# Cross-attention layer followed by a shared and routed expert feed-forward

A Trainium2 kernel in raw Bass, and a series of changes to it. Each change is traced through the code, then its result is given.

Stage one loads `x` into `y` and `ctx_4096` octet by octet, normalises and transposes tokens, and projects them to keys and values, which go to DRAM scratch. Most matmuls run as `three_pass` over high and low halves: the scalar engine makes the high half, the vector engine the low half, the tensor engine multiplies. Stage two runs the attention softmax and adds the gated result into `y`; `route` picks experts and scatters normalised rows into slots; `experts` runs the slots, gathers their rows back and adds them with the shared expert into `y`, which SP stores. Each engine has its own instruction stream, and semaphores with cumulative counts order the streams, many buffers having two copies chosen by parity.

## The inputs

The reference program's inputs, by name, type and shape:

~~~text
x: float32 [32, 64, 512]
ctx_4096: float32 [32, 64, 512]
g_xattn: float32 [1]
g_ffn: float32 [1]
L0_xattn_Wq: float32 [512, 4096]
L0_xattn_Wk: float32 [512, 512]
L0_xattn_Wv: float32 [512, 512]
L0_xattn_Wo: float32 [4096, 512]
L0_ffn_router_w: float32 [512, 16]
L0_ffn_router_b: float32 [16]
L0_ffn_router_bias: float32 [16]
L0_ffn_ew1: float32 [16, 512, 128]
L0_ffn_eb1: float32 [16, 128]
L0_ffn_ew2: float32 [16, 512, 128]
L0_ffn_eb2: float32 [16, 128]
L0_ffn_ew3: float32 [16, 128, 512]
L0_ffn_eb3: float32 [16, 512]
L0_ffn_sw1: float32 [512, 256]
L0_ffn_sb1: float32 [256]
L0_ffn_sw2: float32 [512, 256]
L0_ffn_sb2: float32 [256]
L0_ffn_sw3: float32 [256, 512]
L0_ffn_sb3: float32 [512]
~~~

## The kernel

This version passes the check below. Parts that the changes do not touch are left out, as marked.

~~~python
from contextlib import ExitStack
import numpy as np
import concourse.bass as bass
import concourse.mybir as mybir
from concourse.alu_op_type import AluOpType as ALU
ACT = mybir.ActivationFunctionType
AX = mybir.AxisListType
F32 = mybir.dt.float32
F32R = mybir.dt.float32r
P = 128
BATCH = 32
SQ = 64
SC = 64
D = 512
C = D // P
DH = 128
NKV = 4
HG = 8
T = BATCH * SQ
TILES = T // P
OCTETS = T // 512
QUADS = T // 256
QB = 4
KEYS = SQ + SC
E = 16
GROUPS = 4
INTER = 128
EPS = 1e-5
SCALE = DH ** -0.5
LOWEST = -3.0e38
class Buffers:
    def __init__(self, nc, stack):
        self.nc, self.stack = nc, stack
    def sb(self, name, shape, dt=F32):
        return self.stack.enter_context(self.nc.sbuf_tensor(name, shape, dt))
    def ps(self, name, shape, dt=F32):
        return self.stack.enter_context(self.nc.psum_tensor(name, shape, dt))
    def sem(self, name):
        return self.stack.enter_context(self.nc.semaphore(name))
def f32(ap):
    return ap.bitcast(F32)
def first(i):
    return isinstance(i, int) and i == 0
def three_pass(pe, out, w_hi, w_lo, x_hi, x_lo, first, last):
    pe.matmul(out, w_hi, x_hi, start=first, stop=False)
    pe.matmul(out, w_lo, x_hi, start=False, stop=False)
    return pe.matmul(out, w_hi, x_lo, start=False, stop=last)
def stage_one(nc, a, common, scratch):
    y, ident, ones_r = common["y"], common["ident"], common["ones_r"]
    gain_attn, gain_ffn = common["gain_attn"], common["gain_ffn"]
    with ExitStack() as stack:
# ... lines 52 to 90 left out
        out_hi_made = b.sem("out_hi_made")
        out_lo_made = b.sem("out_lo_made")
        k_stored = [b.sem(f"k_stored{i}") for i in range(2)]
        v_stored = [b.sem(f"v_stored{i}") for i in range(2)]
        x_stored = b.sem("x_stored")
        x_v = a["x"].rearrange("b s d -> (b s) d").rearrange("(o i p) d -> o p i d", i=4, p=P)
        ctx_v = a["ctx_4096"].rearrange("b s d -> (b s) d").rearrange("(o i p) d -> o p i d", i=4, p=P)
        UNITS = 8
        JOBS = 16
        block = stack.enter_context(nc.Block())
        @block.sync
        def _(sp):
            sp.dma_start(ctx_raw[:], ctx_v[0]).then_inc(ctx_in, 16)
            sp.dma_start(y[:, 0:4, :], x_v[0]).then_inc(x_in, 16)
            sp.dma_start(kv_raw[:, 0], a["L0_xattn_Wv"].rearrange("(c p) n -> p c n", p=P)).then_inc(kv_in, 16)
            sp.wait_ge(kv_in, 16)
            sp.dma_start(kv_raw[:, 1], a["L0_xattn_Wk"].rearrange("(c p) n -> p c n", p=P)).then_inc(kv_in, 16)
            for o in range(1, OCTETS):
                sp.wait_ge(x_in, 16 * o)
                sp.dma_start(y[:, 4 * o:4 * o + 4, :], x_v[o]).then_inc(x_in, 16)
            def octet(o, more):
                for u in range(UNITS):
                    src, i = u % 2, u // 2
                    if u == 7:
                        if more:
                            sp.wait_ge(transposed, UNITS * o + 7)
                            sp.dma_start(ctx_raw[:], ctx_v[o + 1]).then_inc(ctx_in, 16)
                    sp.wait_ge(out_lo_made, JOBS * o + u + 1)
                    for bb in range(2):
                        batch = (i % 2) * 2 + bb
                        dst = scratch["v"][:, 2 * o + i // 2, src * 64:src * 64 + 64, batch]
                        sp.dma_start(dst.rearrange("g t h d -> t g (h d)"),
                                     f32(v_out[u % 2][64 * bb:64 * bb + 64]).rearrange("t g h d -> t g (h d)")
                                     ).then_inc(v_stored[u % 2], 16)
                for half in range(2):
                    for s, tok in enumerate((tok_hi, tok_lo)):
                        sp.dma_start(scratch["x"][2 * o + half, :, s],
                                     f32(tok[:, 1, :, 256 * half:256 * half + 256])).then_inc(x_stored, 16)
                for g in range(NKV):
                    sp.wait_ge(out_lo_made, JOBS * o + UNITS + 2 * g + 2)
                    sp.dma_start(scratch["k"][g, bass.ds(2 * o, 2)].rearrange("q p n -> p q n"),
                                 f32(k_out[g % 2][:]).rearrange("p q h b k -> p q (h b k)")
                                 ).then_inc(k_stored[g % 2], 16)
            with sp.Fori(0, OCTETS - 1) as o:
                octet(o, True)
            octet(OCTETS - 1, False)
            for i in range(2):
                sp.wait_ge(k_stored[i], 16 * OCTETS * NKV // 2)
                sp.wait_ge(v_stored[i], 16 * OCTETS * UNITS)
            sp.wait_ge(x_stored, 16 * 4 * OCTETS)
        @block.gpsimd
        def _(pool):
            pool.memset(ident[:], 0.0).then_inc(consts_made, 1)
            pool.memset(ones[:], 1.0).then_inc(consts_made, 1)
            pool.memset(eps[:], EPS).then_inc(consts_made, 1)
            pool.wait_ge(consts_made, 3)
            pool.affine_select(out=ident[:], in_=ident[:], compare_op=ALU.not_equal, fill=1.0, base=0,
                               pattern=[[-1, P]], channel_multiplier=1).then_inc(consts_made, 1)
            for i, name in enumerate(("g_xattn", "g_ffn")):
                src = a[name].rearrange("(a b) -> a b", a=1).to_broadcast([P, 1])
                pool.dma_start(gates[:, i:i + 1], src).then_inc(gates_in, 16)
        @block.scalar
        def _(act):
            def std_of(lo, hi):
                act.wait_ge(meanvar_made, hi)
                act.activation(std[:, lo:hi], mean_var[:, lo:hi, 1], ACT.Sqrt, bias=eps[:]).then_inc(std_made, 1)
            act.wait_ge(consts_made, 4)
            act.wait_ge(gates_in, 32)
            act.activation(gain_attn[:], gates[:, 0:1], ACT.Tanh).then_inc(gains_made, 1)
            act.activation(gain_ffn[:], gates[:, 1:2], ACT.Tanh).then_inc(gains_made, 1)
            act.activation(ones_r[:], ones[:], ACT.Copy).then_inc(ones_copied, 1)
            std_of(0, 4)
            for i, hi in enumerate((wv_hi, wk_hi)):
                act.wait_ge(kv_in, 16 * (i + 1))
                act.activation(hi[:], kv_raw[:, i], ACT.Copy).then_inc(kv_hi_made, 1)
            def octet(o):
                def tok(u):
                    src, i = u % 2, u // 2
                    act.wait_ge(transposed, UNITS * o + u + 1)
                    if u == 0 and not first(o):
                        act.wait_ge(x_stored, 64 * o)
                    act.activation(tok_hi[:, src, :, i * P:(i + 1) * P], ps_t[u % 2][:],
                                   ACT.Copy).then_inc(tok_hi_made, 1)
                def v_job(u):
                    act.wait_ge(projected, JOBS * o + u + 1)
                    if not (first(o) and u < 2):
                        act.wait_ge(v_stored[u % 2], 32 * (4 * o + u // 2))
                    act.activation(v_out[u % 2][:, :, 0, :], ps_a[u % 2][:].rearrange("p (g d) -> p g d", g=NKV),
                                   ACT.Copy).then_inc(out_hi_made, 1)
                tok(0)
                for u in range(1, UNITS):
                    tok(u)
                    v_job(u - 1)
                v_job(UNITS - 1)
                if first(o):
                    std_of(4, TILES)
                for g in range(NKV):
                    for src in range(2):
                        job = UNITS + 2 * g + src
                        act.wait_ge(projected, JOBS * o + job + 1)
                        if src == 0 and not (first(o) and g < 2):
                            act.wait_ge(k_stored[g % 2], 16 * (2 * o + g // 2))
                        act.activation(k_out[g % 2][:, :, 0, :, 64 * src:64 * src + 64],
                                       ps_a[job % 2][:].rearrange("p (q b t) -> p q b t", q=2, b=QB),
                                       ACT.Copy).then_inc(out_hi_made, 1)
            octet(0)
            with act.Fori(1, OCTETS) as o:
                octet(o)
        @block.vector
        def _(dve):
            def stats_of(lo, hi):
                for n in range(lo, hi):
                    dve.bn_stats(stats[:, n, :], y[:, n, :]).then_inc(stats_made, 1)
                for n in range(lo, hi):
                    dve.wait_ge(stats_made, n + 1)
                    dve.bn_aggr(mean_var[:, n, :], stats[:, n, :]).then_inc(meanvar_made, 1)
            def rstd_of(lo, hi, count):
                dve.wait_ge(std_made, count)
                dve.reciprocal(rstd[:, lo:hi], std[:, lo:hi]).then_inc(rstd_made, 1)
            dve.wait_ge(x_in, 16)
            stats_of(0, 4)
            rstd_of(0, 4, 1)
            dve.wait_ge(rstd_made, 1)
            def normalise(o, i):
                if not (first(o) and i < 2):
                    dve.wait_ge(transposed, UNITS * o + 2 * i - 2)
                n = 4 * o + i
                n = slice(n, n + 1) if first(o) else bass.ds(n, 1)
                dve.tensor_scalar(normed[i % 2][:], y[:, n, :].squeeze(1), mean_var[:, n, 0],
                                  rstd[:, n], ALU.subtract, ALU.mult).then_inc(normed_made, 1)
            def octet(o):
                def tok_low(u):
                    src, i = u % 2, u // 2
                    dve.wait_ge(tok_hi_made, UNITS * o + u + 1)
                    dve.tensor_tensor(tok_lo[:, src, :, i * P:(i + 1) * P], ps_t[u % 2][:],
                                      f32(tok_hi[:, src, :, i * P:(i + 1) * P]),
                                      ALU.subtract).then_inc(tok_lo_made, 1)
                def v_low(u):
                    dve.wait_ge(out_hi_made, JOBS * o + u + 1)
                    dve.tensor_tensor(v_out[u % 2][:, :, 1, :], ps_a[u % 2][:].rearrange("p (g d) -> p g d", g=NKV),
                                      f32(v_out[u % 2][:, :, 0, :]), ALU.subtract).then_inc(out_lo_made, 1)
                normalise(o, 0)
                normalise(o, 1)
                tok_low(0)
                if first(o):
                    dve.wait_ge(kv_hi_made, 1)
                    dve.tensor_tensor(wv_lo[:], kv_raw[:, 0], f32(wv_hi[:]), ALU.subtract).then_inc(kv_lo_made, 1)
                for u in range(1, UNITS):
                    tok_low(u)
                    if u in (1, 3):
                        normalise(o, 2 + u // 2)
                    v_low(u - 1)
                    if first(o) and u < 7:
                        if u % 2:
                            dve.wait_ge(x_in, 16 * (u // 2 + 2))
                        stats_of(2 + 2 * u, 4 + 2 * u)
                v_low(UNITS - 1)
                if first(o):
                    dve.wait_ge(kv_hi_made, 2)
                    dve.tensor_tensor(wk_lo[:], kv_raw[:, 1], f32(wk_hi[:]), ALU.subtract).then_inc(kv_lo_made, 1)
                if first(o):
                    rstd_of(4, TILES, 2)
                    dve.wait_ge(rstd_made, 2)
                for g in range(NKV):
                    for src in range(2):
                        job = UNITS + 2 * g + src
                        keys = slice(64 * src, 64 * src + 64)
                        dve.wait_ge(out_hi_made, JOBS * o + job + 1)
                        for q in range(2):
                            last = dve.tensor_tensor(
                                k_out[g % 2][:, q, 1, :, keys],
                                ps_a[job % 2][:, 256 * q:256 * q + 256].rearrange("p (b t) -> p b t", b=QB),
                                f32(k_out[g % 2][:, q, 0, :, keys]), ALU.subtract)
                        last.then_inc(out_lo_made, 1)
# ... lines 265 to 268 left out
        def _(pe):
            pe.wait_ge(consts_made, 4)
            def octet(o):
                def transposes(u):
                    src, i = u % 2, u // 2
                    if u == 0:
                        pe.wait_ge(ctx_in, 16 * (o + 1))
                    if src == 1:
                        pe.wait_ge(normed_made, 4 * o + i + 1)
                    if not (first(o) and u < 2):
                        pe.wait_ge(tok_lo_made, UNITS * o + u - 1)
                    tile = normed[i % 2] if src else ctx_raw[:, i, :]
                    for c in range(C):
                        last = pe.transpose(ps_t[u % 2][:, c, :], tile[:, c * P:(c + 1) * P], ident[:])
                    last.then_inc(transposed, 1)
                def free_ps_a(job):
                    if not (first(o) and job < 2):
                        pe.wait_ge(out_lo_made, JOBS * o + job - 1)
                def v_job(u):
                    src, i = u % 2, u // 2
                    if first(o) and u == 0:
                        pe.wait_ge(kv_lo_made, 1)
                    pe.wait_ge(tok_lo_made, UNITS * o + u + 1)
                    free_ps_a(u)
                    for c in range(C):
                        t = slice(i * P, (i + 1) * P)
                        last = three_pass(pe, ps_a[u % 2][:], tok_hi[:, src, c, t], tok_lo[:, src, c, t],
                                          wv_hi[:, c, :], wv_lo[:, c, :], c == 0, c == C - 1)
                    last.then_inc(projected, 1)
                transposes(0)
                for u in range(1, UNITS):
                    transposes(u)
                    v_job(u - 1)
                v_job(UNITS - 1)
                if first(o):
                    pe.wait_ge(kv_lo_made, 2)
                for g in range(NKV):
                    for src in range(2):
                        job = UNITS + 2 * g + src
                        free_ps_a(job)
                        for c in range(C):
                            n = slice(g * DH, (g + 1) * DH)
                            last = three_pass(pe, ps_a[job % 2][:], wk_hi[:, c, n], wk_lo[:, c, n],
                                              tok_hi[:, src, c, :], tok_lo[:, src, c, :], c == 0, c == C - 1)
                        last.then_inc(projected, 1)
            octet(0)
            with pe.Fori(1, OCTETS) as o:
                octet(o)
# ... lines 317 to 326 left out
STEPS = NKV * BATCH
# ... lines 328 to 343 left out
def stage_two(nc, a, common, scratch):
    y, ones_r, gain = common["y"], common["ones_r"], common["gain_attn"]
    with ExitStack() as stack:
# ... lines 347 to 404 left out
        PIECES = 8
# ... lines 406 to 418 left out
        PER_OCTET = scratch["slots_x"].shape[0] // (STEPS // 8 * P)
# ... lines 420 to 422 left out
        def _(sp):
# ... lines 424 to 428 left out
            def load_xt(quad_in_head, parity):
                sp.dma_start(f32(xt[parity][:]), scratch["x"][quad_in_head]).then_inc(xt_in[parity], 16)
            def load_kt(g, quad_in_head, parity):
                sp.dma_start(f32(kt[parity][:]).rearrange("p h b k -> p (h b k)"),
                             scratch["k"][g, quad_in_head]).then_inc(kt_in[parity], 16)
            def load_vt(g, quad_in_head, parity):
                sp.dma_start(f32(vt[parity][:]), scratch["v"][g, quad_in_head]).then_inc(vt_in[parity], 16)
            for i in range(PIECES):
                load_piece(0, i)
# ... lines 438 to 443 left out
            def octet(t, o, g):
                for half in range(2):
                    q = 2 * t + half
                    if isinstance(t, int) and q == QUADS * NKV - 1:
                        break
                    wraps = isinstance(o, int) and o == 3 and half == 1
                    next_quad = 0 if wraps else 2 * o + half + 1
                    head = g - 1 if isinstance(o, int) and o == 3 and not wraps else g
                    after = (2 * o + half + 2) % 8 if isinstance(o, int) else 2 * o + half + 2
                    if not (isinstance(t, int) and q + 2 >= QUADS * NKV):
                        sp.wait_ge(queries, 4 * q + 4)
                        load_xt(after, half)
                    if not first(q):
                        sp.wait_ge(scored, 4 * q)
                    load_kt(head, next_quad, 1 - half)
                    if not first(q):
                        sp.wait_ge(weighted, 4 * q)
                    load_vt(head, next_quad, 1 - half)
                    if half == 0 and isinstance(o, int) and o == 3 and not isinstance(t, int):
                        for i in range(4):
                            load_piece(g, i)
                    if half == 1 and isinstance(o, int) and o == 3 and not isinstance(t, int):
                        load_piece(g, 4)
                        load_piece(g, 5)
                    if half == 0 and isinstance(o, int) and o == 0 and not isinstance(t, int):
                        load_piece(g, 6)
                        load_piece(g, 7)
                if first(t):
                    sp.wait_ge(col_made, 2)
                sp.dma_start(slots_v[t], zeros[:].to_broadcast([P, PER_OCTET, D])).then_inc(cleared, 16)
# ... lines 474 to 476 left out
        def _(pool):
            def step(m, parity):
                pool.wait_ge(scores_copied, m + 1)
                if not (isinstance(m, int) and m < 2):
                    pool.wait_ge(shifted, m - 1)
                    pool.tensor_tensor(turn[:], ones_col[:], ones_col[:], ALU.add)
                pool.partition_all_reduce(s_max[parity][:], s_sb[parity][:], KEYS,
                                          bass.bass_isa.ReduceOp.max).then_inc(max_made, 1)
            pool.memset(ones_col[:], 1.0).then_inc(col_made, 1)
            pool.memset(zeros[:], 0.0).then_inc(col_made, 1)
            pool.wait_ge(col_made, 2)
            step(0, 0)
            step(1, 1)
            with pool.Fori(1, STEPS // 2) as i:
                step(2 * i, 0)
                step(2 * i + 1, 1)
        @block.scalar
        def _(act):
            def split_piece(g, i):
                act.wait_ge(raw_in[i % 2], 16 * (4 * g + i // 2 + 1))
                if not first(g):
                    if i < 4:
                        act.wait_ge(queries, 32 * g - 4 + i + 1)
                    else:
                        act.wait_ge(halves, 32 * g - 1 + (i - 4) // 2)
                act.activation(piece_of(wq_hi, wo_hi, i), piece_raw(i), ACT.Copy).then_inc(w_hi_made, 1)
            def query_hi(quad, quad_parity, p):
                act.wait_ge(queries, 4 * quad + p + 1)
                if p == 0 and not (isinstance(quad, int) and quad < 2):
                    act.wait_ge(scored, 4 * quad - 4)
                act.activation(q_hi[quad_parity][:, 2 * p:2 * p + 2, :],
                               ps_q[p % 2][:].rearrange("p (h t) -> p h t", h=2),
                               ACT.Copy).then_inc(q_hi_made, 1)
            def step(s, o, g):
                m, j = s.m, s.j
# ... lines 512 to 518 left out
                if s.scores:
                    act.wait_ge(scored, m + 1)
                    if s.at_least(2):
                        act.wait_ge(p_lo_made, m - 1)
                    act.activation(s_sb[j % 2][:], ps_s[j % 2][:], ACT.Copy).then_inc(scores_copied, 1)
                if s.pv:
                    act.wait_ge(o_made, m - 1)
# ... lines 526 to 528 left out
                    act.activation(o_hi[1 - s.pair_parity][:, :, token], o_sb[:],
                                   ACT.Copy).then_inc(o_hi_made, 1)
                if s.query:
                    query_hi(s.quad, (1 + j // 4) % 2, j % 4)
# ... lines 533 to 543 left out
        def _(dve):
            def split_piece(g, i):
                dve.wait_ge(w_hi_made, PIECES * g + i + 1)
                dve.tensor_tensor(piece_of(wq_lo, wo_lo, i), piece_raw(i), f32(piece_of(wq_hi, wo_hi, i)),
                                  ALU.subtract).then_inc(w_lo_made, 1)
            def query_lo(quad, quad_parity, p):
                dve.wait_ge(q_hi_made, 4 * quad + p + 1)
                dve.tensor_tensor(q_lo[quad_parity][:, 2 * p:2 * p + 2, :],
                                  ps_q[p % 2][:].rearrange("p (h t) -> p h t", h=2),
                                  f32(q_hi[quad_parity][:, 2 * p:2 * p + 2, :]),
                                  ALU.subtract).then_inc(q_lo_made, 1)
            def add_pair(s, tile):
                dve.wait_ge(halves, s.m - 4)
                dve.scalar_tensor_tensor(out=y[:, tile, :], in0=ps_y[:], scalar=gain[:], in1=y[:, tile, :],
                                         op0=ALU.mult, op1=ALU.add).then_inc(added, 1)
            def step(s, o, g):
# ... lines 560 to 563 left out
                if s.exp:
                    r = (j + 1) % 2
                    dve.wait_ge(max_made, m)
                    dve.tensor_tensor(s_sb[r][:], s_sb[r][:], s_max[r][:], ALU.subtract).then_inc(shifted, 1)
                if s.pv:
                    dve.wait_ge(summed, m - 1)
# ... lines 570 to 576 left out
                if s.exp:
                    dve.wait_ge(exp_made, m)
                    dve.tensor_tensor(p_lo[r][:], s_sb[r][:], f32(p_hi[r][:]), ALU.subtract).then_inc(p_lo_made, 1)
                if s.pv:
                    dve.wait_ge(rsum_rows_made, m - 1)
# ... lines 582 to 586 left out
                    dve.tensor_tensor(o_lo[1 - s.pair_parity][:, :, token], o_sb[:],
                                      f32(o_hi[1 - s.pair_parity][:, :, token]), ALU.subtract).then_inc(o_lo_made, 1)
                if s.query:
                    query_lo(s.quad, (1 + j // 4) % 2, j % 4)
# ... lines 591 to 602 left out
        def _(pe):
# ... lines 604 to 611 left out
            def step(s, o, g):
                t, m, j = s.t, s.m, s.j
                last_octet = isinstance(o, int) and o == 3
                if s.pv:
# ... lines 616 to 622 left out
                    pe.matmul(ps_sum[:], ones_r[:], p_hi[r][:], start=True, stop=False)
                    pe.matmul(ps_sum[:], ones_r[:], p_lo[r][:], start=False, stop=True).then_inc(summed, 1)
                    if s.at_least(4):
                        pe.wait_ge(o_made, m - 3)
# ... lines 627 to 670 left out
SLOT = 256
SLOTS = (2 * T + E * (SLOT - 1)) // SLOT
ROOM = -(-SLOTS // 2) * 2
# ... lines 674 to 717 left out
    def dve_h(self, dve, o):
        r = o % 2
        if o >= 2:
            dve.wait_ge(self.h_lo_made, o - 1)
        dve.wait_ge(self.silu_made, o + 1)
        dve.scalar_tensor_tensor(out=self.h_sb[r], in0=self.ps_up[2 * r + 1][:],
                                 scalar=self.moe["shared_bias"][:, 1, self.half:self.half + 1],
                                 in1=self.silu[r], op0=ALU.add, op1=ALU.mult).then_inc(self.h_made, 1)
        dve.wait_ge(self.h_hi_made, o + 1)
        dve.tensor_tensor(self.h_lo[r][:], self.h_sb[r], f32(self.h_hi[r][:]),
                          ALU.subtract).then_inc(self.h_lo_made, 1)
    def dve_add(self, dve, o, gain, combined=None):
        for i in range(4):
            dve.wait_ge(self.down_done, 4 * o + i + 1)
            n = 4 * o + i
            if combined is not None:
                dve.wait_ge(combined, 2 * n + 2)
            dve.scalar_tensor_tensor(out=self.y[:, n, :], in0=self.ps_down[i][:], scalar=gain[:],
                                     in1=self.y[:, n, :], op0=ALU.mult, op1=ALU.add).then_inc(self.y_added, 1)
# ... lines 737 to 773 left out
def route(nc, a, common, scratch, moe):
    y, ident, gain, ones_r = common["y"], common["ident"], common["gain_ffn"], common["ones_r"]
    x_hi, x_lo = moe["x_hi"], moe["x_lo"]
    with ExitStack() as stack:
# ... lines 778 to 882 left out
        SMALL = 16 * len(small)
# ... lines 884 to 887 left out
        def _(sp):
            for dst, src in small:
                sp.dma_start(dst, src).then_inc(small_in, 16)
            shared.load(sp, a)
        @block.gpsimd
        def _(pool):
            def iota(dst, step, base=0, per_partition=0):
                pool.iota(dst, pattern=[[step, dst.shape[1]]], base=base, channel_multiplier=per_partition,
                          allow_small_or_imprecise_dtypes=True).then_inc(consts_made, 1)
            pool.memset(eps[:], EPS).then_inc(consts_made, 1)
            iota(order[:], -1, base=E)
            iota(thresholds[:], SLOT)
            iota(slot_numbers[:], 1)
            iota(partition[:], 1, per_partition=1)
            pool.memset(earlier[:], 1.0).then_inc(consts_made, 1)
            pool.memset(before[:], 1.0).then_inc(consts_made, 1)
            pool.wait_ge(consts_made, 7)
            pool.affine_select(out=earlier[:], in_=earlier[:], compare_op=ALU.is_gt, fill=0.0, base=0,
                               pattern=[[1, P]], channel_multiplier=-1).then_inc(consts_made, 1)
            pool.affine_select(out=before[:], in_=before[:], compare_op=ALU.is_gt, fill=0.0, base=0,
                               pattern=[[1, E], [-1, E]], channel_multiplier=0).then_inc(consts_made, 1)
            pool.wait_ge(rows_made, 1)
            for n in range(TILES):
                for i in range(2):
                    pool.indirect_dma_start(
                        out=scratch["slots_x"],
                        out_offset=bass.IndirectOffsetOnAxis(ap=moe["rows"][:, i, n:n + 1], axis=0),
                        in_=normed[:, n, :], in_offset=None).then_inc(scattered, 16)
            pool.wait_ge(scattered, 16 * 2 * TILES)
        @block.scalar
        def _(act):
            act.wait_ge(small_in, SMALL)
            for hi, _, raw in splits:
                act.activation(hi[:], raw[:], ACT.Copy).then_inc(small_hi_made, 1)
            act.wait_ge(consts_made, 9)
            act.activation(earlier_r[:], earlier[:], ACT.Copy).then_inc(small_hi_made, 1)
            def x_high(n):
                act.wait_ge(transposed, n + 1)
                act.activation(x_hi[:, :, n * P:(n + 1) * P], ps_t[n % 2], ACT.Copy).then_inc(x_hi_made, 1)
            def std_of(o):
                act.wait_ge(meanvar_made, 4 * o + 4)
                tiles = slice(4 * o, 4 * o + 4)
                act.activation(std[:, tiles], mean_var[:, tiles, 1], ACT.Sqrt, bias=eps[:]).then_inc(std_made, 1)
            def copy_logits(o):
                act.wait_ge(logits_t_done, o + 1)
                if o >= 2:
                    act.wait_ge(logits_turned, o - 1)
                act.activation(logits_t[:, o % 2], ps_l, ACT.Identity, bias=rb[:]).then_inc(logits_t_copied, 1)
            std_of(0)
            std_of(1)
            for n in range(TILES):
                x_high(n)
                if n % 4 == 1 and n > 4:
                    copy_logits(n // 4 - 1)
                if n % 4 == 0 and 2 <= n // 4 + 1 < OCTETS:
                    std_of(n // 4 + 1)
            copy_logits(OCTETS - 1)
            shared.act_split(act)
            act.wait_ge(logits_shifted, 1)
            act.activation(probs[:], marks[:], ACT.Exp).then_inc(exp_made, 1)
            shared.act_job(act, 0)
            for i in range(4):
                act.wait_ge(gates_turned, i + 1)
                if i >= 2:
                    act.wait_ge(b3_done, 4 * (i - 1))
                act.activation(gates_hi[i % 2][:], ps_g[i % 2][0:E + 1, :], ACT.Copy).then_inc(gates_hi_made, 1)
            for o in range(1, OCTETS):
                shared.act_job(act, o)
        @block.vector
        def _(dve):
            def stats_of(lo, hi):
                for n in range(lo, hi):
                    dve.bn_stats(stats[:, n, :], y[:, n, :]).then_inc(stats_made, 1)
                for n in range(lo, hi):
                    dve.wait_ge(stats_made, n + 1)
                    dve.bn_aggr(mean_var[:, n, :], stats[:, n, :]).then_inc(meanvar_made, 1)
            def normalise(n):
                dve.tensor_scalar(normed[:, n, :], y[:, n, :], mean_var[:, n, 0:1], rstd[:, n:n + 1],
                                  ALU.subtract, ALU.mult).then_inc(normed_made, 1)
            def x_low(n):
                dve.wait_ge(x_hi_made, n + 1)
                tokens = slice(n * P, (n + 1) * P)
                dve.tensor_tensor(x_lo[:, :, tokens], ps_t[n % 2], f32(x_hi[:, :, tokens]),
                                  ALU.subtract).then_inc(x_lo_made, 1)
            stats_of(0, 4)
            dve.wait_ge(bias_turned, 1)
            dve.tensor_copy(moe["shared_bias"][:].rearrange("p i s -> p (i s)"),
                            ps_bias[:, 0:4]).then_inc(bias_copied, 1)
            for i, (hi, lo, raw) in enumerate(splits):
                dve.wait_ge(small_hi_made, i + 1)
                dve.tensor_tensor(lo[:], raw[:], f32(hi[:]), ALU.subtract).then_inc(small_lo_made, 1)
            def rstd_of(o):
                tiles = slice(4 * o, 4 * o + 4)
                dve.wait_ge(std_made, o + 1)
                dve.reciprocal(rstd[:, tiles], std[:, tiles]).then_inc(rstd_made, 1)
                dve.wait_ge(rstd_made, o + 1)
            rstd_of(0)
            normalise(0)
# ... lines 986 to 1009 left out
            def take_best(i):
# ... lines 1011 to 1014 left out
                link(dve.tensor_tensor(chosen[i][:], marks[:], spread(row[:], E), ALU.is_equal))
            dve.wait_ge(logits_turned, OCTETS)
            link(dve.tensor_copy(logits[:].rearrange("p n e -> p (n e)"), ps_turn[:, 0:TILES * E]))
            link(dve.tensor_reduce(row[:], logits[:], AX.X, ALU.max))
            dve.tensor_tensor(marks[:], logits[:], spread(row[:], E), ALU.subtract).then_inc(logits_shifted, 1)
            for g in range(GROUPS):
                link(dve.memset(rank[:, :, g], float(GROUPS - 1 - g)))
# ... lines 1022 to 1045 left out
            dve.wait_ge(mask_made, 1)
            dve.tensor_tensor(gates[:, :, 0:E], scores[:], f32(mask[:]), ALU.mult).then_inc(gates_made, 1)
            link(dve.memset(row[:], 1.0))
            dve.tensor_scalar(gates[:, :, E:E + 1], row[:].unsqueeze(2), gain[:], None, ALU.mult).then_inc(gates_made, 1)
            shared.dve_h(dve, 0)
            dve.wait_ge(ranked, 1)
# ... lines 1052 to 1071 left out
            link(dve.tensor_scalar(slot_expert_f[:], slot_expert_f[:], float(E - 1), None, ALU.min))
            dve.tensor_scalar(slot_hot[:], slot_expert_f[0:E], partition[0:E], None, ALU.is_equal).then_inc(hot_made, 1)
            dve.tensor_copy(moe["slot_expert"][:], slot_expert_f[:])
            dve.wait_ge(slot_bias_done, 1)
# ... lines 1076 to 1080 left out
            for i in range(4):
# ... lines 1082 to 1084 left out
                dve.tensor_tensor(gates_lo[i % 2][:], ps_g[i % 2][0:E + 1, :], f32(gates_hi[i % 2][:]),
                                  ALU.subtract).then_inc(gates_lo_made, 1)
                if i:
                    for n in range(4 * i - 4, 4 * i):
# ... lines 1089 to 1096 left out
        def _(pe):
# ... lines 1098 to 1132 left out
            pe.matmul(ps_rank[:, 0:TILES * E], earlier_r[:], masks, start=True, stop=True)
            pe.matmul(ps_rank[:, TILES * E:2 * TILES * E], ones_r[:], masks, start=True, stop=True).then_inc(ranked, 1)
            shared.pe_up(pe, 1)
            def turn_gates(i):
# ... lines 1137 to 1166 left out
def experts(nc, a, common, scratch, moe, out):
    y, ident, gain = common["y"], common["ident"], common["gain_ffn"]
    with ExitStack() as stack:
# ... lines 1170 to 1205 left out
        ROWS = len(row_bufs)
# ... lines 1207 to 1212 left out
        LAST = SLOTS - 1
# ... lines 1214 to 1225 left out
        def _(sp):
            def load_x(s, r):
                if late(s, 2):
                    sp.wait_ge(turned, 2 * s - 2)
                sp.dma_start(rows_in[r][:], slots_x[s]).then_inc(x_in[r], 16)
            def load_w(s, r):
                if late(s, 2):
                    sp.wait_ge(w_up_lo_made, s - 1)
                    sp.wait_ge(w_down_lo_made, s - 1)
                column = slice(s, s + 1) if isinstance(s, int) else bass.ds(s, 1)
                e = sp.value_load(moe["slot_expert"][0:1, column], min_val=0, max_val=E - 1)
                for i, name in enumerate(("L0_ffn_ew1", "L0_ffn_ew2")):
                    sp.dma_start(w_raw[r][:, i].rearrange("p (c n) -> p c n", c=C),
                                 a[name][e].rearrange("(c p) n -> p c n", p=P)).then_inc(w_in[r], 16)
                sp.dma_start(w_raw[r][:, 2], a["L0_ffn_ew3"][e]).then_inc(w_in[r], 16)
            def slot(s, r):
                load_x(s, r)
                load_w(s, r)
                if late(s, 4):
                    store(s - 4, r)
            def store(s, r):
                sp.wait_ge(y_out_made, 2 * s + 2)
                sp.dma_start(slots_y[s], y_out[r][:]).then_inc(y_stored[r], 16)
            shared.load(sp, a)
            over_slots(sp, slot)
            for s in range(SLOTS - 4, SLOTS):
                store(s, s % 2)
            for n in range(0, TILES, 2):
                sp.wait_ge(shared.y_added, n + 2)
                sp.dma_start(out_v[n // 2], y[:, n:n + 2, :]).then_inc(stored, 16)
            sp.wait_ge(stored, 16 * TILES // 2)
        @block.gpsimd
        def _(pool):
            pool.wait_ge(y_stored[0], 16 * (SLOTS - SLOTS // 2))
            pool.wait_ge(y_stored[1], 16 * (SLOTS // 2))
            for g in range(2 * TILES):
                n, i = g // 2, g % 2
                if g >= ROWS:
                    pool.wait_ge(combined, g - ROWS + 1)
                pool.indirect_dma_start(
                    out=row_bufs[g % ROWS], out_offset=None, in_=scratch["slots_y"],
                    in_offset=bass.IndirectOffsetOnAxis(ap=moe["rows"][:, i, n:n + 1], axis=0),
                ).then_inc(gathered[g % ROWS], 16)
        @block.scalar
        def _(act):
            def xs_high(s, r):
                for half in range(2):
                    act.wait_ge(turned, 2 * s + half + 1)
                    if late(s, 2):
                        act.wait_ge(up_done, s - 1)
                    act.activation(xs_hi[r][:, :, P * half:P * half + P], ps_t[half], ACT.Copy).then_inc(xs_hi_made, 1)
            def w_up_high(s, r):
                act.wait_ge(w_in[r], 24 * (s - r) + 48)
                if late(s, 2):
                    act.wait_ge(up_done, s - 1)
                act.activation(w_hi[r][:, 0:2], w_raw[r][:, 0:2], ACT.Copy).then_inc(w_up_hi_made, 1)
            def w_down_high(s, r):
                if late(s, 2):
                    act.wait_ge(down_done, 2 * s - 2)
                act.activation(w_hi[r][:, 2], w_raw[r][:, 2], ACT.Copy).then_inc(w_down_hi_made, 1)
            def evacuate(s, r):
                for half in range(2):
                    act.wait_ge(down_done, 2 * s + half + 1)
                    if late(s, 2):
                        act.wait_ge(y_stored[r], 8 * (s - r))
                    act.activation(y_out[r][:, half], ps_down[2 * r + half][:], ACT.Copy).then_inc(y_out_made, 1)
            def slot(s, r):
                if not (isinstance(s, int) and s == LAST):
                    xs_high(s + 1, 1 - r)
                    w_up_high(s + 1, 1 - r)
                act.wait_ge(up_done, s + 1)
                if late(s, 2):
                    act.wait_ge(h_made, s - 1)
                act.activation(silu[r][:], ps_up[r][:, 0], ACT.Silu, bias=biases[r][:, 0:1]).then_inc(silu_made, 1)
                act.wait_ge(h_made, s + 1)
                if late(s, 2):
                    act.wait_ge(down_done, 2 * s - 2)
                act.activation(h_hi[r][:], h_sb[r][:], ACT.Copy).then_inc(h_hi_made, 1)
                if late(s, 1):
                    evacuate(s - 1, 1 - r)
                if not (isinstance(s, int) and s == LAST):
                    w_down_high(s + 1, 1 - r)
            shared.act_split(act)
            xs_high(0, 0)
            w_up_high(0, 0)
            w_down_high(0, 0)
            over_slots(act, slot)
            evacuate(LAST, LAST % 2)
            for o in range(OCTETS):
                shared.act_job(act, o)
        @block.vector
        def _(dve):
            def xs_low(s, r):
                for half in range(2):
                    dve.wait_ge(xs_hi_made, 2 * s + half + 1)
                    part = slice(P * half, P * half + P)
                    dve.tensor_tensor(xs_lo[r][:, :, part], ps_t[half], f32(xs_hi[r][:, :, part]),
                                      ALU.subtract).then_inc(xs_lo_made, 1)
            def w_up_low(s, r):
                dve.wait_ge(w_up_hi_made, s + 1)
# ... lines 1326 to 1333 left out
            def slot(s, r):
# ... lines 1335 to 1337 left out
                if late(s, 2):
                    dve.wait_ge(h_lo_made, s - 1)
                dve.wait_ge(silu_made, s + 1)
                dve.scalar_tensor_tensor(out=h_sb[r][:], in0=ps_up[r][:, 1], scalar=biases[r][:, 1:2], in1=silu[r][:],
                                         op0=ALU.add, op1=ALU.mult).then_inc(h_made, 1)
                dve.wait_ge(h_hi_made, s + 1)
                dve.tensor_tensor(h_lo[r][:], h_sb[r][:], f32(h_hi[r][:]), ALU.subtract).then_inc(h_lo_made, 1)
                if not (isinstance(s, int) and s == LAST):
                    w_down_low(s + 1, 1 - r)
            def combine(o):
                for g in range(8 * o, 8 * o + 8):
                    n, i = g // 2, g % 2
                    dve.wait_ge(gathered[g % ROWS], 16 * (g // ROWS + 1))
                    if i:
                        dve.wait_ge(combined, g)
                    dve.scalar_tensor_tensor(out=y[:, n, :], in0=row_bufs[g % ROWS],
                                             scalar=moe["choice_gates"][:, i, n:n + 1], in1=y[:, n, :],
                                             op0=ALU.mult, op1=ALU.add).then_inc(combined, 1)
            shared.dve_split(dve)
            xs_low(0, 0)
            w_up_low(0, 0)
            w_down_low(0, 0)
            over_slots(dve, slot)
            shared.dve_h(dve, 0)
            for o in range(OCTETS):
                if o + 1 < OCTETS:
                    shared.dve_h(dve, o + 1)
                combine(o)
                shared.dve_add(dve, o, gain, combined)
        @block.tensor
        def _(pe):
            def turn(s, r):
                for half in range(2):
                    if half == 0:
                        pe.wait_ge(x_in[r], 8 * (s - r) + 16)
                    if late(s, 1):
                        pe.wait_ge(xs_lo_made, 2 * s + half - 1)
                    for c in range(C):
                        last = pe.transpose(ps_t[half][:, c, :], rows_in[r][:, half, c * P:(c + 1) * P], ident[:])
                    last.then_inc(turned, 1)
            def up(s, r):
# ... lines 1379 to 1414 left out
INS = ['x', 'ctx_4096', 'g_xattn', 'g_ffn', 'L0_xattn_Wq', 'L0_xattn_Wk', 'L0_xattn_Wv', 'L0_xattn_Wo',
# ... lines 1416 to 1418 left out
def program(nc, a, out):
    scratch = {
        "x": nc.dram_tensor("x_scratch", (QUADS, P, 2, C, 256), F32, kind="Internal").ap(),
        "k": nc.dram_tensor("k_scratch", (NKV, QUADS, P, 2 * QB * KEYS), F32, kind="Internal").ap(),
        "v": nc.dram_tensor("v_scratch", (NKV, QUADS, KEYS, QB, 2, DH), F32, kind="Internal").ap(),
        "slots_x": nc.dram_tensor("slots_x", (ROOM * SLOT, D), F32, kind="Internal").ap(),
        "slots_y": nc.dram_tensor("slots_y", (SLOTS * SLOT, D), F32, kind="Internal").ap(),
# ... lines 1426 to 1438 left out
def kernel(**inputs):
# ... lines 1440 to 1443 left out
    for name in INS:
        arr = np.ascontiguousarray(inputs[name])
        arrays[f"in_{name}"] = arr
        args[name] = nc.dram_tensor(f"in_{name}", arr.shape, mybir.dt.from_np(arr.dtype),
                                    kind="ExternalInput").ap()
    out = nc.dram_tensor("out_0", (BATCH, SQ, D), F32, kind="ExternalOutput").ap()
# ... lines 1450 to 1453 left out
~~~

## The check

Each version is built for the chip and then run in the instruction-level simulator with its race detector on. The run must end, and the outputs must be finite and agree with the reference within bounds. A version can fail by a data race (a PSUM bank conflict among them), a semaphore race, a deadlock, NaN or inf, wrong values, a read of memory that it has not written, or a refusal by the build. The simulator fills memory that was never written with NaN and refuses most reads of bytes that still belong to an earlier tile.

## Change 1, to the kernel above

~~~diff
--- before.py
+++ after.py
@@ -100,9 +100,9 @@
         block = stack.enter_context(nc.Block())
         @block.sync
         def _(sp):
+            sp.dma_start(kv_raw[:, 0], a["L0_xattn_Wv"].rearrange("(c p) n -> p c n", p=P)).then_inc(kv_in, 16)
             sp.dma_start(ctx_raw[:], ctx_v[0]).then_inc(ctx_in, 16)
             sp.dma_start(y[:, 0:4, :], x_v[0]).then_inc(x_in, 16)
-            sp.dma_start(kv_raw[:, 0], a["L0_xattn_Wv"].rearrange("(c p) n -> p c n", p=P)).then_inc(kv_in, 16)
             sp.wait_ge(kv_in, 16)
             sp.dma_start(kv_raw[:, 1], a["L0_xattn_Wk"].rearrange("(c p) n -> p c n", p=P)).then_inc(kv_in, 16)
             for o in range(1, OCTETS):
@@ -154,15 +154,15 @@
             def std_of(lo, hi):
                 act.wait_ge(meanvar_made, hi)
                 act.activation(std[:, lo:hi], mean_var[:, lo:hi, 1], ACT.Sqrt, bias=eps[:]).then_inc(std_made, 1)
+            def split_hi(i, hi):
+                act.wait_ge(kv_in, 16 * (i + 1))
+                act.activation(hi[:], kv_raw[:, i], ACT.Copy).then_inc(kv_hi_made, 1)
+            split_hi(0, wv_hi)
             act.wait_ge(consts_made, 4)
             act.wait_ge(gates_in, 32)
             act.activation(gain_attn[:], gates[:, 0:1], ACT.Tanh).then_inc(gains_made, 1)
             act.activation(gain_ffn[:], gates[:, 1:2], ACT.Tanh).then_inc(gains_made, 1)
             act.activation(ones_r[:], ones[:], ACT.Copy).then_inc(ones_copied, 1)
-            std_of(0, 4)
-            for i, hi in enumerate((wv_hi, wk_hi)):
-                act.wait_ge(kv_in, 16 * (i + 1))
-                act.activation(hi[:], kv_raw[:, i], ACT.Copy).then_inc(kv_hi_made, 1)
             def octet(o):
                 def tok(u):
                     src, i = u % 2, u // 2
@@ -178,9 +178,13 @@
                     act.activation(v_out[u % 2][:, :, 0, :], ps_a[u % 2][:].rearrange("p (g d) -> p g d", g=NKV),
                                    ACT.Copy).then_inc(out_hi_made, 1)
                 tok(0)
+                if first(o):
+                    std_of(0, 4)
                 for u in range(1, UNITS):
                     tok(u)
                     v_job(u - 1)
+                    if first(o) and u == 3:
+                        split_hi(1, wk_hi)
                 v_job(UNITS - 1)
                 if first(o):
                     std_of(4, TILES)
@@ -207,10 +211,9 @@
             def rstd_of(lo, hi, count):
                 dve.wait_ge(std_made, count)
                 dve.reciprocal(rstd[:, lo:hi], std[:, lo:hi]).then_inc(rstd_made, 1)
-            dve.wait_ge(x_in, 16)
-            stats_of(0, 4)
-            rstd_of(0, 4, 1)
-            dve.wait_ge(rstd_made, 1)
+            def split_low(i, lo, hi):
+                dve.wait_ge(kv_hi_made, i + 1)
+                dve.tensor_tensor(lo[:], kv_raw[:, i], f32(hi[:]), ALU.subtract).then_inc(kv_lo_made, 1)
             def normalise(o, i):
                 if not (first(o) and i < 2):
                     dve.wait_ge(transposed, UNITS * o + 2 * i - 2)
~~~

The change loads and splits `Wv` first, moves the scalar engine's `std_of(0, 4)` and `wk_hi` split into the first octet, and replaces the vector engine's opening statistics with a `split_low` helper. Two things are to be checked: whether `mean_var` and `rstd` for tiles 0 to 3 are written before `normalise` reads them, and whether `meanvar_made` can reach 4 without needing `tok(1)`.

In `octet(0)` the vector engine issues `normalise(o, 0)` first, and the guard `if not (first(o) and i < 2):` skips its only wait. The call reads `y[:, n, :]`, `mean_var[:, n, 0]` and `rstd[:, n]`. The diff deletes `dve.wait_ge(x_in, 16)`, `stats_of(0, 4)` and `rstd_of(0, 4, 1)`. The remaining `stats_of(2 + 2 * u, 4 + 2 * u)` for u from 1 to 6 and `rstd_of(4, TILES, 2)` cover tiles 4 to 15, so tiles 0 to 3 get no statistics.

`std_of(0, 4)` waits for `meanvar_made` at 4. The earliest increments come after `tok_low(1)`, which waits for `tok_hi_made` at 2, and `tok(1)` stands behind `std_of(0, 4)` on the scalar queue. That circle is a second fault, met later.

`normalise(o, 0)` comes first and waits for nothing, while `y[:, 0:4, :]` is filled by SP's third DMA. So the vector engine reads `y` before anything has written it.

Verdict: it reads memory that it has not written, or goes out of bounds.

Result: the version read memory that it had not written, or went out of bounds.

~~~text
RuntimeError: Attempt to read data for sbuf tensor y (id: 6) accessed memory that's uninitialized
~~~

## Change 2, to the kernel above

~~~diff
--- before.py
+++ after.py
@@ -100,9 +100,9 @@
         block = stack.enter_context(nc.Block())
         @block.sync
         def _(sp):
+            sp.dma_start(kv_raw[:, 0], a["L0_xattn_Wv"].rearrange("(c p) n -> p c n", p=P)).then_inc(kv_in, 16)
             sp.dma_start(ctx_raw[:], ctx_v[0]).then_inc(ctx_in, 16)
             sp.dma_start(y[:, 0:4, :], x_v[0]).then_inc(x_in, 16)
-            sp.dma_start(kv_raw[:, 0], a["L0_xattn_Wv"].rearrange("(c p) n -> p c n", p=P)).then_inc(kv_in, 16)
             sp.wait_ge(kv_in, 16)
             sp.dma_start(kv_raw[:, 1], a["L0_xattn_Wk"].rearrange("(c p) n -> p c n", p=P)).then_inc(kv_in, 16)
             for o in range(1, OCTETS):
@@ -154,15 +154,15 @@
             def std_of(lo, hi):
                 act.wait_ge(meanvar_made, hi)
                 act.activation(std[:, lo:hi], mean_var[:, lo:hi, 1], ACT.Sqrt, bias=eps[:]).then_inc(std_made, 1)
+            def split_hi(i, hi):
+                act.wait_ge(kv_in, 16 * (i + 1))
+                act.activation(hi[:], kv_raw[:, i], ACT.Copy).then_inc(kv_hi_made, 1)
+            split_hi(0, wv_hi)
             act.wait_ge(consts_made, 4)
             act.wait_ge(gates_in, 32)
             act.activation(gain_attn[:], gates[:, 0:1], ACT.Tanh).then_inc(gains_made, 1)
             act.activation(gain_ffn[:], gates[:, 1:2], ACT.Tanh).then_inc(gains_made, 1)
             act.activation(ones_r[:], ones[:], ACT.Copy).then_inc(ones_copied, 1)
-            std_of(0, 4)
-            for i, hi in enumerate((wv_hi, wk_hi)):
-                act.wait_ge(kv_in, 16 * (i + 1))
-                act.activation(hi[:], kv_raw[:, i], ACT.Copy).then_inc(kv_hi_made, 1)
             def octet(o):
                 def tok(u):
                     src, i = u % 2, u // 2
@@ -178,9 +178,13 @@
                     act.activation(v_out[u % 2][:, :, 0, :], ps_a[u % 2][:].rearrange("p (g d) -> p g d", g=NKV),
                                    ACT.Copy).then_inc(out_hi_made, 1)
                 tok(0)
+                if first(o):
+                    std_of(0, 4)
                 for u in range(1, UNITS):
                     tok(u)
                     v_job(u - 1)
+                    if first(o) and u == 3:
+                        split_hi(1, wk_hi)
                 v_job(UNITS - 1)
                 if first(o):
                     std_of(4, TILES)
@@ -207,10 +211,9 @@
             def rstd_of(lo, hi, count):
                 dve.wait_ge(std_made, count)
                 dve.reciprocal(rstd[:, lo:hi], std[:, lo:hi]).then_inc(rstd_made, 1)
-            dve.wait_ge(x_in, 16)
-            stats_of(0, 4)
-            rstd_of(0, 4, 1)
-            dve.wait_ge(rstd_made, 1)
+            def split_low(i, lo, hi):
+                dve.wait_ge(kv_hi_made, i + 1)
+                dve.tensor_tensor(lo[:], kv_raw[:, i], f32(hi[:]), ALU.subtract).then_inc(kv_lo_made, 1)
             def normalise(o, i):
                 if not (first(o) and i < 2):
                     dve.wait_ge(transposed, UNITS * o + 2 * i - 2)
@@ -229,12 +232,17 @@
                     dve.wait_ge(out_hi_made, JOBS * o + u + 1)
                     dve.tensor_tensor(v_out[u % 2][:, :, 1, :], ps_a[u % 2][:].rearrange("p (g d) -> p g d", g=NKV),
                                       f32(v_out[u % 2][:, :, 0, :]), ALU.subtract).then_inc(out_lo_made, 1)
+                if first(o):
+                    split_low(0, wv_lo, wv_hi)
+                    tok_low(0)
+                    dve.wait_ge(x_in, 16)
+                    stats_of(0, 4)
+                    rstd_of(0, 4, 1)
+                    dve.wait_ge(rstd_made, 1)
                 normalise(o, 0)
                 normalise(o, 1)
-                tok_low(0)
-                if first(o):
-                    dve.wait_ge(kv_hi_made, 1)
-                    dve.tensor_tensor(wv_lo[:], kv_raw[:, 0], f32(wv_hi[:]), ALU.subtract).then_inc(kv_lo_made, 1)
+                if not first(o):
+                    tok_low(0)
                 for u in range(1, UNITS):
                     tok_low(u)
                     if u in (1, 3):
@@ -244,10 +252,9 @@
                         if u % 2:
                             dve.wait_ge(x_in, 16 * (u // 2 + 2))
                         stats_of(2 + 2 * u, 4 + 2 * u)
+                    if first(o) and u == 3:
+                        split_low(1, wk_lo, wk_hi)
                 v_low(UNITS - 1)
-                if first(o):
-                    dve.wait_ge(kv_hi_made, 2)
-                    dve.tensor_tensor(wk_lo[:], kv_raw[:, 1], f32(wk_hi[:]), ALU.subtract).then_inc(kv_lo_made, 1)
                 if first(o):
                     rstd_of(4, TILES, 2)
                     dve.wait_ge(rstd_made, 2)
@@ -296,9 +303,12 @@
                                           wv_hi[:, c, :], wv_lo[:, c, :], c == 0, c == C - 1)
                     last.then_inc(projected, 1)
                 transposes(0)
+                if first(o):
+                    v_job(0)
                 for u in range(1, UNITS):
                     transposes(u)
-                    v_job(u - 1)
+                    if not (first(o) and u == 1):
+                        v_job(u - 1)
                 v_job(UNITS - 1)
                 if first(o):
                     pe.wait_ge(kv_lo_made, 2)
~~~

The change loads and splits `Wv` first, runs the first octet's `v_job(0)` before `transposes(1)`, and moves the first statistics into that octet and the `Wk` split to its unit 3 on the scalar and vector engines. Two things are to be checked: whether `v_job(0)`'s waits on `kv_lo_made` and `tok_lo_made` can be met before `transposes(1)`, and whether `std_of(0, 4)` and `rstd_of(0, 4, 1)` complete before `normalise(o, 0)`.

`v_job(0)` on the tensor engine waits for `kv_lo_made` at 1 and `tok_lo_made` at 1. The first comes from `split_low(0, wv_lo, wv_hi)`, the vector engine's first work, which needs `kv_hi_made` at 1 from `split_hi(0, wv_hi)`, and that needs only `kv_in` at 16. The second comes from `tok_low(0)`, which needs `tok(0)`, which needs `transposed` at 1 from `transposes(0)`. Ahead of `tok(0)` stand waits on `consts_made` and `gates_in`, fed by the gpsimd engine. No link of either chain uses `transposes(1)`, so both waits are met.

On the vector queue `dve.wait_ge(x_in, 16)` and `stats_of(0, 4)` follow `tok_low(0)` and bring `meanvar_made` to 4. On the scalar queue `std_of(0, 4)` follows `tok(0)`, which is already satisfied, and raises `std_made` to 1. `rstd_of(0, 4, 1)` then writes `rstd`, and `dve.wait_ge(rstd_made, 1)` holds `normalise(o, 0)` until it is complete. `normed_made` then reaches 1, which is what `transposes(1)` waits for. At u = 3 `split_hi(1, wk_hi)` follows the scalar engine's `v_job(2)` and waits for `kv_in` at 32, and `split_low(1, wk_lo, wk_hi)` follows `v_low(2)`, so `kv_lo_made` reaches the 2 that the tensor engine waits for before its key jobs.

Verdict: it passes the check.

Result: the version passed the check.

## Change 3, on top of change 2

~~~diff
--- before.py
+++ after.py
@@ -158,11 +158,6 @@
                 act.wait_ge(kv_in, 16 * (i + 1))
                 act.activation(hi[:], kv_raw[:, i], ACT.Copy).then_inc(kv_hi_made, 1)
             split_hi(0, wv_hi)
-            act.wait_ge(consts_made, 4)
-            act.wait_ge(gates_in, 32)
-            act.activation(gain_attn[:], gates[:, 0:1], ACT.Tanh).then_inc(gains_made, 1)
-            act.activation(gain_ffn[:], gates[:, 1:2], ACT.Tanh).then_inc(gains_made, 1)
-            act.activation(ones_r[:], ones[:], ACT.Copy).then_inc(ones_copied, 1)
             def octet(o):
                 def tok(u):
                     src, i = u % 2, u // 2
@@ -179,12 +174,16 @@
                                    ACT.Copy).then_inc(out_hi_made, 1)
                 tok(0)
                 if first(o):
+                    act.wait_ge(consts_made, 4)
+                    act.wait_ge(gates_in, 32)
+                    act.activation(gain_attn[:], gates[:, 0:1], ACT.Tanh).then_inc(gains_made, 1)
+                    act.activation(gain_ffn[:], gates[:, 1:2], ACT.Tanh).then_inc(gains_made, 1)
+                    act.activation(ones_r[:], ones[:], ACT.Copy).then_inc(ones_copied, 1)
                     std_of(0, 4)
+                    split_hi(1, wk_hi)
                 for u in range(1, UNITS):
                     tok(u)
                     v_job(u - 1)
-                    if first(o) and u == 3:
-                        split_hi(1, wk_hi)
                 v_job(UNITS - 1)
                 if first(o):
                     std_of(4, TILES)
@@ -241,7 +240,9 @@
                     dve.wait_ge(rstd_made, 1)
                 normalise(o, 0)
                 normalise(o, 1)
-                if not first(o):
+                if first(o):
+                    split_low(1, wk_lo, wk_hi)
+                else:
                     tok_low(0)
                 for u in range(1, UNITS):
                     tok_low(u)
@@ -252,8 +253,6 @@
                         if u % 2:
                             dve.wait_ge(x_in, 16 * (u // 2 + 2))
                         stats_of(2 + 2 * u, 4 + 2 * u)
-                    if first(o) and u == 3:
-                        split_low(1, wk_lo, wk_hi)
                 v_low(UNITS - 1)
                 if first(o):
                     rstd_of(4, TILES, 2)
@@ -1270,12 +1269,12 @@
             pool.wait_ge(y_stored[1], 16 * (SLOTS // 2))
             for g in range(2 * TILES):
                 n, i = g // 2, g % 2
-                if g >= ROWS:
-                    pool.wait_ge(combined, g - ROWS + 1)
+                if g >= 4:
+                    pool.wait_ge(combined, g - 3)
                 pool.indirect_dma_start(
-                    out=row_bufs[g % ROWS], out_offset=None, in_=scratch["slots_y"],
+                    out=y_out[g % 4 // 2][:, g % 2, :], out_offset=None, in_=scratch["slots_y"],
                     in_offset=bass.IndirectOffsetOnAxis(ap=moe["rows"][:, i, n:n + 1], axis=0),
-                ).then_inc(gathered[g % ROWS], 16)
+                ).then_inc(gathered[g % 4], 16)
         @block.scalar
         def _(act):
             def xs_high(s, r):
@@ -1357,10 +1356,10 @@
             def combine(o):
                 for g in range(8 * o, 8 * o + 8):
                     n, i = g // 2, g % 2
-                    dve.wait_ge(gathered[g % ROWS], 16 * (g // ROWS + 1))
+                    dve.wait_ge(gathered[g % 4], 16 * (g // 4 + 1))
                     if i:
                         dve.wait_ge(combined, g)
-                    dve.scalar_tensor_tensor(out=y[:, n, :], in0=row_bufs[g % ROWS],
+                    dve.scalar_tensor_tensor(out=y[:, n, :], in0=y_out[g % 4 // 2][:, g % 2, :],
                                              scalar=moe["choice_gates"][:, i, n:n + 1], in1=y[:, n, :],
                                              op0=ALU.mult, op1=ALU.add).then_inc(combined, 1)
             shared.dve_split(dve)
@@ -1368,12 +1367,15 @@
             w_up_low(0, 0)
             w_down_low(0, 0)
             over_slots(dve, slot)
-            shared.dve_h(dve, 0)
             for o in range(OCTETS):
-                if o + 1 < OCTETS:
-                    shared.dve_h(dve, o + 1)
-                combine(o)
-                shared.dve_add(dve, o, gain, combined)
+                shared.dve_h(dve, o)
+                if o:
+                    shared.dve_add(dve, o - 1, gain)
+                    dve.wait_ge(shared.y_added, 4 * o)
+                    combine(o - 1)
+            shared.dve_add(dve, OCTETS - 1, gain)
+            dve.wait_ge(shared.y_added, 4 * OCTETS)
+            combine(OCTETS - 1)
         @block.tensor
         def _(pe):
             def turn(s, r):
~~~

The change moves stage one's gains and `Wk` split after `tok(0)`, gathers expert rows into `y_out`, and runs `shared.dve_add` before `combine`. Two things are to be checked: whether every store from `y_out` has landed before a gather overwrites it, and whether `y[:, n:n + 2, :]` holds all its additions when `shared.y_added` releases its store to `out_v`.

The gpsimd queue opens with `pool.wait_ge(y_stored[0], 16 * (SLOTS - SLOTS // 2))` and the matching wait on `y_stored[1]`. `SLOTS` is 8176 // 256 = 31, so the waits are for 256 and 240: all 16 even and all 15 odd stores, at 16 each. Within the gathers, four pieces of `y_out` rotate, and `pool.wait_ge(combined, g - 3)` requires the addition of gather `g - 4`. The first place holds.

`dve_add` is now called without `combined`, so its wait `dve.wait_ge(combined, 2 * n + 2)` is not issued, and it raises `y_added` before any expert row of its octet is added. SP waits `sp.wait_ge(shared.y_added, n + 2)`; for n = 0 two additions release the DMA that reads `y[:, 0:2, :]`.

The vector engine waits for `y_added` at 4 and enters `combine(0)`. Its first operation waits only for `gathered[0]` and writes `y[:, 0, :]`; that operation and the wait before it say nothing of `stored`. The write therefore races the DMA's read of `y`, and the output can lack the expert rows.

Verdict: it fails with a data race.

Result: the version failed with a data race.

~~~text
RaceCondition: Single-core race (core 0)
WRITE(y) without proper synchronization with prior op READ(y) that updates stored to 16, but this WRITE only waited on stored >= 0. The prior op is SDMA packets on HWDGE queue of SP (qSPDynamicHW) engines 0,1,2,3,4,5,6,7,8,9,10,11,12,13,14,15 (#420 on engine 0).
Prior Instruction I-7906 :  SP DMACopy wait:S[s_y_added1]>=2 out=[dt.float32@out_0_set:[[512, 128], [65536, 2], [1, 512]]] in=[dt.float32@y_set:[[8192, 128], [512, 2], [1, 512]]] queue=qSPDynamicHW mode=Copy oob_is_err=True cce_op=AluOpType.bypass single_packet=False ant_dge_precooked=True  update:S[stored]+=16
[cut]
~~~

## Change 4, on top of change 2

~~~diff
--- before.py
+++ after.py
@@ -158,11 +158,6 @@
                 act.wait_ge(kv_in, 16 * (i + 1))
                 act.activation(hi[:], kv_raw[:, i], ACT.Copy).then_inc(kv_hi_made, 1)
             split_hi(0, wv_hi)
-            act.wait_ge(consts_made, 4)
-            act.wait_ge(gates_in, 32)
-            act.activation(gain_attn[:], gates[:, 0:1], ACT.Tanh).then_inc(gains_made, 1)
-            act.activation(gain_ffn[:], gates[:, 1:2], ACT.Tanh).then_inc(gains_made, 1)
-            act.activation(ones_r[:], ones[:], ACT.Copy).then_inc(ones_copied, 1)
             def octet(o):
                 def tok(u):
                     src, i = u % 2, u // 2
@@ -179,12 +174,16 @@
                                    ACT.Copy).then_inc(out_hi_made, 1)
                 tok(0)
                 if first(o):
+                    act.wait_ge(consts_made, 4)
+                    act.wait_ge(gates_in, 32)
+                    act.activation(gain_attn[:], gates[:, 0:1], ACT.Tanh).then_inc(gains_made, 1)
+                    act.activation(gain_ffn[:], gates[:, 1:2], ACT.Tanh).then_inc(gains_made, 1)
+                    act.activation(ones_r[:], ones[:], ACT.Copy).then_inc(ones_copied, 1)
                     std_of(0, 4)
+                    split_hi(1, wk_hi)
                 for u in range(1, UNITS):
                     tok(u)
                     v_job(u - 1)
-                    if first(o) and u == 3:
-                        split_hi(1, wk_hi)
                 v_job(UNITS - 1)
                 if first(o):
                     std_of(4, TILES)
@@ -241,7 +240,9 @@
                     dve.wait_ge(rstd_made, 1)
                 normalise(o, 0)
                 normalise(o, 1)
-                if not first(o):
+                if first(o):
+                    split_low(1, wk_lo, wk_hi)
+                else:
                     tok_low(0)
                 for u in range(1, UNITS):
                     tok_low(u)
@@ -252,8 +253,6 @@
                         if u % 2:
                             dve.wait_ge(x_in, 16 * (u // 2 + 2))
                         stats_of(2 + 2 * u, 4 + 2 * u)
-                    if first(o) and u == 3:
-                        split_low(1, wk_lo, wk_hi)
                 v_low(UNITS - 1)
                 if first(o):
                     rstd_of(4, TILES, 2)
~~~

The change moves the scalar engine's gains and `ones_r` copy after the first `tok(0)`, and brings both halves of the `Wk` split ahead of the first octet's unit loop. Two things are to be checked: whether `eps` is ready when `std_of(0, 4)` reads it, and whether `split_hi(1, wk_hi)` can run without waiting on work that the vector engine issues after `split_low(1, wk_lo, wk_hi)`.

`eps` is written by `pool.memset(eps[:], EPS).then_inc(consts_made, 1)`, one of three memsets. The `affine_select` that gives the fourth increment is issued only after `pool.wait_ge(consts_made, 3)`. On the scalar queue `act.wait_ge(consts_made, 4)` still precedes `std_of(0, 4)`, now after `tok(0)`, so `eps` is complete when it is read as bias. `gates` is covered by `act.wait_ge(gates_in, 32)`, two DMAs of 16.

`split_hi(1, wk_hi)` waits for `kv_in` at 32. SP waits for 16 from `Wv` before it issues the `Wk` load, so 32 means both have landed. Ahead of it on the scalar queue, `tok(0)` needs `transposed` at 1 and `std_of(0, 4)` needs `meanvar_made` at 4. The vector engine makes those four in `stats_of(0, 4)`, ahead of `split_low(1, wk_lo, wk_hi)`.

`rstd_of(0, 4, 1)` needs `std_made` at 1, which precedes `split_hi(1, wk_hi)`. `kv_hi_made` then reaches 2, `split_low(1, wk_lo, wk_hi)` runs, and `kv_lo_made` reaches the 2 that the key jobs wait for.

Verdict: it passes the check.

Result: the version passed the check.
